# Attention inner loop: full-height score and value matmuls, PSUM banks alternating per head pair, finer softmax-denominator steps, and a rebuilt schedule for the background work

A Trainium2 kernel in raw Bass for eight cores, reviewed for correctness before it was run.

## The reference

~~~python
import numpy as np
import jax
import jax.numpy as jnp
def _softmax(x, axis=-1):
    return jax.nn.softmax(x, axis=axis)
def _gelu(x):
    return jax.nn.gelu(x, approximate=True)
def _silu(x):
    return jax.nn.silu(x)
def _sigmoid(x):
    return jax.nn.sigmoid(x)
def _layernorm(x, axis=-1, eps=1e-5):
    m = jnp.mean(x, axis=axis, keepdims=True)
    v = jnp.var(x, axis=axis, keepdims=True)
    return (x - m) / jnp.sqrt(v + eps)
def _scatter_add(tgt, idx, src, axis=0):
    return tgt.at[idx].add(src)
def _segment_sum(src, seg, n):
    return jax.ops.segment_sum(src, seg, n)
kernel_name = 'mk_seq_postln_d1_jaxref_1024_7bf56a'
def setup_inputs(seed: int = 0):
    np.random.seed(seed)
    _w = jnp.asarray
    def _L0_attn_setup():
        import jax, jax.numpy as jnp
        import numpy as np
        B, S, D = (2, 2048, 1024)
        H = 16
        DH = D // H
        DR = 16
        SD = DH - DR
        DC = 128
        ROPE_SCALE = 40.0
        def _rotary_cos_sin(seq_len):
            inv_freq = 1.0 / 10000.0 ** (jnp.arange(0, DR // 2, 2, dtype=jnp.float32) / (DR // 2))
            t = jnp.arange(seq_len, dtype=jnp.float32) / ROPE_SCALE
            freqs = jnp.einsum('i,j->ij', t, inv_freq)
            emb = jnp.concatenate([freqs, freqs], axis=-1)
            cos = jnp.cos(emb)[None, :, None, :]
            sin = jnp.sin(emb)[None, :, None, :]
            return (cos, sin)
        def _rotate_half(x):
            x1, x2 = jnp.split(x, 2, axis=-1)
            return jnp.concatenate([-x2, x1], axis=-1)
        def _apply_rotary(x, cos, sin):
            half = cos.shape[-1]
            x_rot, x_base = (x[..., :half], x[..., half:])
            x_rot = x_rot * cos + _rotate_half(x_rot) * sin
            return jnp.concatenate([x_rot, x_base], axis=-1)
        key = jax.random.key(seed)
        ks = jax.random.split(key, 18)
        std = 0.02
        p = {'h': jax.random.normal(ks[0], (B, S, D), dtype=jnp.float32), 'W_dkv': jax.random.normal(ks[1], (D, DC), dtype=jnp.float32) * std, 'b_dkv': jnp.zeros((DC,), dtype=jnp.float32), 'W_dq': jax.random.normal(ks[2], (D, DC), dtype=jnp.float32) * std, 'b_dq': jnp.zeros((DC,), dtype=jnp.float32), 'W_uk': jax.random.normal(ks[3], (DC, H * SD), dtype=jnp.float32) * std, 'b_uk': jnp.zeros((H * SD,), dtype=jnp.float32), 'W_uv': jax.random.normal(ks[4], (DC, H * DH), dtype=jnp.float32) * std, 'b_uv': jnp.zeros((H * DH,), dtype=jnp.float32), 'W_uq': jax.random.normal(ks[5], (DC, H * SD), dtype=jnp.float32) * std, 'b_uq': jnp.zeros((H * SD,), dtype=jnp.float32), 'W_qr': jax.random.normal(ks[6], (DC, H * DR), dtype=jnp.float32) * std, 'b_qr': jnp.zeros((H * DR,), dtype=jnp.float32), 'W_kr': jax.random.normal(ks[7], (D, H * DR), dtype=jnp.float32) * std, 'b_kr': jnp.zeros((H * DR,), dtype=jnp.float32), 'W_o': jax.random.normal(ks[8], (H * DH, D), dtype=jnp.float32) * std, 'b_o': jnp.zeros((D,), dtype=jnp.float32)}
        return p
    _L0_attn_in = _L0_attn_setup()
    def _L0_ffn_setup():
        import jax, jax.numpy as jnp
        import numpy as np
        INT4_QMAX = 7.0
        def simulate_quantize_int4(w):
            scale = jnp.max(jnp.abs(w)) / INT4_QMAX
            q = jnp.clip(jnp.round(w / scale), -8.0, 7.0)
            return q * scale
        key = jax.random.key(seed)
        k_x, k_w, k_bias, k_a, k_b = jax.random.split(key, 5)
        d_in, features, rank = (1024, 1024, 16)
        x = jax.random.normal(k_x, (4, 8192, d_in), dtype=jnp.float32)
        kernel = jax.random.normal(k_w, (d_in, features), dtype=jnp.float32)
        bias = jax.random.normal(k_bias, (features,), dtype=jnp.float32)
        a = jax.random.normal(k_a, (d_in, rank), dtype=jnp.float32) * (1.0 / np.sqrt(d_in))
        b = jax.random.normal(k_b, (rank, features), dtype=jnp.float32) * 0.01
        return {'x': x, 'kernel': kernel, 'bias': bias, 'a': a, 'b': b}
    _L0_ffn_in = _L0_ffn_setup()
    _d = {
        "L0_attn_h": _L0_attn_in["h"],
        "L0_attn_W_dkv": _L0_attn_in["W_dkv"],
        "L0_attn_b_dkv": _L0_attn_in["b_dkv"],
        "L0_attn_W_dq": _L0_attn_in["W_dq"],
        "L0_attn_b_dq": _L0_attn_in["b_dq"],
        "L0_attn_W_uk": _L0_attn_in["W_uk"],
        "L0_attn_b_uk": _L0_attn_in["b_uk"],
        "L0_attn_W_uv": _L0_attn_in["W_uv"],
        "L0_attn_b_uv": _L0_attn_in["b_uv"],
        "L0_attn_W_uq": _L0_attn_in["W_uq"],
        "L0_attn_b_uq": _L0_attn_in["b_uq"],
        "L0_attn_W_qr": _L0_attn_in["W_qr"],
        "L0_attn_b_qr": _L0_attn_in["b_qr"],
        "L0_attn_W_kr": _L0_attn_in["W_kr"],
        "L0_attn_b_kr": _L0_attn_in["b_kr"],
        "L0_attn_W_o": _L0_attn_in["W_o"],
        "L0_attn_b_o": _L0_attn_in["b_o"],
        "L0_ffn_kernel": _L0_ffn_in["kernel"],
        "L0_ffn_bias": _L0_ffn_in["bias"],
        "L0_ffn_a": _L0_ffn_in["a"],
        "L0_ffn_b": _L0_ffn_in["b"],
    }
    _x0 = _d["L0_attn_h"]
    _d["L0_attn_h"] = jax.random.normal(jax.random.fold_in(jax.random.key(seed), 1), (8, 4096, 1024), dtype=_x0.dtype)
    del _x0
    return _d
def reference(L0_attn_h, L0_attn_W_dkv, L0_attn_b_dkv, L0_attn_W_dq, L0_attn_b_dq, L0_attn_W_uk, L0_attn_b_uk, L0_attn_W_uv, L0_attn_b_uv, L0_attn_W_uq, L0_attn_b_uq, L0_attn_W_qr, L0_attn_b_qr, L0_attn_W_kr, L0_attn_b_kr, L0_attn_W_o, L0_attn_b_o, L0_ffn_kernel, L0_ffn_bias, L0_ffn_a, L0_ffn_b):
    def _L0_attn_ref(h, W_dkv, b_dkv, W_dq, b_dq, W_uk, b_uk, W_uv, b_uv, W_uq, b_uq, W_qr, b_qr, W_kr, b_kr, W_o, b_o):
        import jax, jax.numpy as jnp
        import numpy as np
        B, S, D = (2, 2048, 1024)
        H = 16
        DH = D // H
        DR = 16
        SD = DH - DR
        DC = 128
        ROPE_SCALE = 40.0
        def _rotary_cos_sin(seq_len):
            inv_freq = 1.0 / 10000.0 ** (jnp.arange(0, DR // 2, 2, dtype=jnp.float32) / (DR // 2))
            t = jnp.arange(seq_len, dtype=jnp.float32) / ROPE_SCALE
            freqs = jnp.einsum('i,j->ij', t, inv_freq)
            emb = jnp.concatenate([freqs, freqs], axis=-1)
            cos = jnp.cos(emb)[None, :, None, :]
            sin = jnp.sin(emb)[None, :, None, :]
            return (cos, sin)
        def _rotate_half(x):
            x1, x2 = jnp.split(x, 2, axis=-1)
            return jnp.concatenate([-x2, x1], axis=-1)
        def _apply_rotary(x, cos, sin):
            half = cos.shape[-1]
            x_rot, x_base = (x[..., :half], x[..., half:])
            x_rot = x_rot * cos + _rotate_half(x_rot) * sin
            return jnp.concatenate([x_rot, x_base], axis=-1)
        bsz, seq, _ = h.shape
        c_kv = h @ W_dkv + b_dkv
        c_q = h @ W_dq + b_dq
        k = (c_kv @ W_uk + b_uk).reshape(bsz, seq, H, SD)
        v = (c_kv @ W_uv + b_uv).reshape(bsz, seq, H, DH)
        q_base = (c_q @ W_uq + b_uq).reshape(bsz, seq, H, SD)
        q_rot = (c_q @ W_qr + b_qr).reshape(bsz, seq, H, DR)
        k_rot = (h @ W_kr + b_kr).reshape(bsz, seq, H, DR)
        cos, sin = _rotary_cos_sin(seq)
        q_rot = _apply_rotary(q_rot, cos, sin)
        k_rot = _apply_rotary(k_rot, cos, sin)
        q = jnp.concatenate([q_base, q_rot], axis=-1)
        k = jnp.concatenate([k, k_rot], axis=-1)
        scores = jnp.einsum('bqhd,bkhd->bhqk', q, k) / jnp.sqrt(jnp.float32(DH))
        attn = jax.nn.softmax(scores, axis=-1)
        out = jnp.einsum('bhqk,bkhd->bqhd', attn, v)
        return out.reshape(bsz, seq, H * DH) @ W_o + b_o
    def _L0_ffn_ref(x, kernel, bias, a, b):
        import jax, jax.numpy as jnp
        import numpy as np
        INT4_QMAX = 7.0
        def simulate_quantize_int4(w):
            scale = jnp.max(jnp.abs(w)) / INT4_QMAX
            q = jnp.clip(jnp.round(w / scale), -8.0, 7.0)
            return q * scale
        w = simulate_quantize_int4(kernel)
        y = jnp.einsum('bsd,df->bsf', x, w) + bias
        lora = jnp.einsum('bsr,rf->bsf', jnp.einsum('bsd,dr->bsr', x, a), b)
        return y + lora
    x = L0_attn_h
    x = _layernorm(x + _L0_attn_ref(x, L0_attn_W_dkv, L0_attn_b_dkv, L0_attn_W_dq, L0_attn_b_dq, L0_attn_W_uk, L0_attn_b_uk, L0_attn_W_uv, L0_attn_b_uv, L0_attn_W_uq, L0_attn_b_uq, L0_attn_W_qr, L0_attn_b_qr, L0_attn_W_kr, L0_attn_b_kr, L0_attn_W_o, L0_attn_b_o), axis=-1)
    x = _layernorm(x + _L0_ffn_ref(x, L0_ffn_kernel, L0_ffn_bias, L0_ffn_a, L0_ffn_b), axis=-1)
    return x
~~~

## The kernel before

This version passed the check below.

Parts that the change does not touch are left out, as marked.

~~~python
import numpy as np
import ml_dtypes
import concourse.bass as bass
import concourse.mybir as mybir
from concourse.bass_utils import run_bass_kernel_spmd
from contextlib import ExitStack
F32 = mybir.dt.float32
BF16 = mybir.dt.bfloat16
AF = mybir.ActivationFunctionType
ALU = mybir.AluOpType
AX = mybir.AxisListType
bfdt = ml_dtypes.bfloat16
D = 1024
H = 16
NP = H // 2
RANK = 16
MAGIC = 12582912.0
def _host_layout(inp, S):
    f32 = np.float32
    W_uq = np.asarray(inp["L0_attn_W_uq"], f32)
    W_uk = np.asarray(inp["L0_attn_W_uk"], f32)
    b_uq = np.asarray(inp["L0_attn_b_uq"], f32)
# ... lines 23 to 75 left out
        W_uv=np.asarray(inp["L0_attn_W_uv"], f32),
        W_o=np.asarray(inp["L0_attn_W_o"], f32),
        W_ffn=np.asarray(inp["L0_ffn_kernel"], f32),
        a_l=np.asarray(inp["L0_ffn_a"], f32),
    )
SEMS = (
    "ld_small", "ld_buv", "ld_wdkv", "ld_wdq", "ld_wkr", "ld_wk", "ld_wuv", "ld_wq", "ld_tail",
    "ld_ht0", "ld_ht1", "ld_ht2", "ld_ht3", "ld_tabk", "ld_tabq", "st_cq0", "st_cq1", "st_rk",
    "ld_krot", "ld_cq", "st_rqa", "st_rqc",
    "ld_qr0", "ld_qr1", "ld_qr2", "ld_qr3", "ld_qr4", "ld_qr5", "ld_qr6", "ld_qr7",
    "ld_rec", "st_wo", "st_wf", "ld_wj0", "ld_wj1", "st_max", "ld_max",
    "ld_wo0", "ld_wo1", "ld_wo2", "ld_wo3", "ld_wf0", "ld_wf1", "ld_wf2", "ld_wf3", "ld_wfk",
    "ld_x0", "ld_x1", "st_x0", "st_x1", "st_out0", "st_out1",
    "ld_xe0", "ld_xe1", "ld_xe2", "ld_xe3", "st_end",
    "init", "bias_in", "x1b_done", "bias_e",
    "mm_ckv", "mm_cq", "mm_kr", "mm_kn", "mm_v", "s_done", "pv_done", "mm_misc",
    "mm_oe", "tr_e", "mm_ze", "mm_fe",
    "ev_ckv", "ev_cq", "ev_kr", "ev_kn", "exp_done", "ln_act", "x1b_e", "x1t_e", "fin_e", "lnr_e",
    "rope_k", "ev_v", "rope_q", "ev_misc", "pv_free", "rec_done", "nrm_done", "ln_dve",
    "wj_free", "wq1", "wqz", "wscl", "add_e", "bn_e", "mv_e", "x1_e", "z_e", "nb_e",
)
def build_program(S):
    NQT = S // 512
    NKC = S // 128
    NSP = S // 512
    NPAIR = NQT * NP
    NG = NPAIR * NKC
    TU = NP * NKC
    LAST = NQT - 1
    nc = bass.Bass("TRN2", target_bir_lowering=False)
    dr = {}
    def din(name, shape, dt=F32):
        dr[name] = nc.dram_tensor(name, list(shape), dt, kind="ExternalInput").ap()
    din("h", (S, D))
    din("hT", (D, S))
    din("W_dkv", (D, 128))
    din("W_dq", (D, 128))
# ... lines 113 to 133 left out
    out_d = nc.dram_tensor("out", [S, D], F32, kind="ExternalOutput").ap()
    def scratch(name, shape, dt):
        return nc.dram_tensor(name, list(shape), dt, kind="Internal").ap()
# ... lines 137 to 150 left out
    X = sbt("X", [128, 2048], F32)
    x1b = sbt("x1b", [128, 1024], BF16)
    wq_sb = sbt("wq_sb", [128, 1024], BF16)
    wqr_sb = sbt("wqr_sb", [128, 256], BF16)
    a_sb = sbt("a_sb", [128, 128], BF16)
    bpad_sb = sbt("bpad_sb", [128, 1024], BF16)
    bo_sb = sbt("bo_sb", [128, 1024], BF16)
    bf_sb = sbt("bf_sb", [128, 1024], BF16)
    ident_sb = sbt("ident_sb", [128, 128], BF16)
    ones_sb = sbt("ones_sb", [128, 32], BF16)
    cq_sb = sbt("cq_sb", [128, 512], BF16)
    cos_sb = sbt("cos_sb", [128, 512], BF16)
    sin_sb = sbt("sin_sb", [128, 512], BF16)
    qra = sbt("qra", [128, 512], BF16)
    qrs = sbt("qrs", [128, 512], BF16)
    qrc = sbt("qrc", [128, 512], BF16)
    rec = sbt("rec", [128, 256], F32)
    rbc = sbt("rbc", [128, 512], F32)
    xs = sbt("xs", [128, 512], F32)
    zb_sb = sbt("zb_sb", [128, 128], BF16)
    bdkv_sb = sbt("bdkv_sb", [128, 1], F32)
    bdq_sb = sbt("bdq_sb", [128, 1], F32)
    bqc_sb = sbt("bqc_sb", [128, NP], F32)
    bkc_sb = sbt("bkc_sb", [128, NP], F32)
    bqr_sb = sbt("bqr_sb", [128, 2], F32)
    bkr_sb = sbt("bkr_sb", [128, 2], F32)
    eps_sb = sbt("eps_sb", [128, 1], F32)
    bns = sbt("bns", [128, 12], F32)
    mv = sbt("mv", [128, 2], F32)
    lnv = sbt("lnv", [128, 1], F32)
    rstd = sbt("rstd", [128, 1], F32)
    gmax = sbt("gmax", [128, 9], F32)
    scl = sbt("scl", [128, 3], F32)
    wjs = sbt("wjs", [128, 4 * 32], F32)
    assert nc.sbuf_bytes_remaining >= 0
    PS = nc.alloc_psum_tensor("PS", [128, 4096], F32)
    PSb = PS.ap().bitcast(BF16)
    def bank(b):
        return PS[:, 512 * b:512 * (b + 1)]
    def Xh(n, half):
        return X[:, 1024 * (n % 2) + 512 * half:1024 * (n % 2) + 512 * (half + 1)]
    def Xt(n):
        return X[:, 1024 * (n % 2):1024 * (n % 2 + 1)]
    def osb_pair(qt, p):
        o = 4096 * (qt % 2) + 512 * p
        return osb[:, o:o + 512]
# ... lines 197 to 205 left out
    wdkv_sb, wdq_sb, wkr_sb = Xb[:, 0:1024], Xb[:, 1024:2048], Xb[:, 2048:4096]
    wk_sb, wuv_sb, buv_sb = Psb[:, 0:1024], Psb[:, 1024:2048], Psb[:, 2048:3072]
    ckv_sb = (Psb[:, 3072:3584], Psb[:, 3584:4096])
    cqst = (x1b[:, 0:512], x1b[:, 512:1024])
    rbcb = rbc.ap().bitcast(BF16)
    kra, krs = rbcb[:, 0:512], rbcb[:, 512:1024]
    krc = rec.ap().bitcast(BF16)
    kcos, ksin = bo_sb[:, 0:512], bf_sb[:, 0:512]
    KsbF = Ksb.ap().bitcast(F32)
    wfk = Ksb[:, 0:8192]
    XE = [KsbF[:, 4096 + 1024 * i:4096 + 1024 * (i + 1)] for i in range(4)]
    x1be = [Vsb[:, 1024 * i:1024 * (i + 1)] for i in range(4)]
    zbe = [Vsb[:, 4096 + 128 * i:4096 + 128 * (i + 1)] for i in range(4)]
    wfk_at = LAST * TU + NKC * 8192 // S
    xe_at = LAST * TU + NKC * 16384 // S
    events = []
    def at(tile, t, st):
        events.append((tile * 256 + t, len(events), st))
    for qt in range(LAST):
        T = qt + 1
        ap_t = {}
        t = 10.0
        for sub in range(4):
            for i in range(8):
                at(T, t, ("o", qt, sub, i // 4, i % 4))
                if sub == 3 and i >= 4:
                    at(T, t + 0.1, ("wf", qt, i % 4))
                t += 2.6
            e = t - 2.6
            at(T, e + 2, ("la", qt, 1, sub))
            at(T, e + 4, ("ap", qt, 1, sub))
            ap_t[sub] = e + 4
            at(T, e + 11.7, ("tr", qt, sub))
        t = 116.0
        for sub in range(4):
            at(T, t, ("z", qt, sub))
            t += 2.7
            for i in range(8):
                at(T, t, ("f", qt, sub, i // 4, i % 4))
                if sub == 3 and i >= 4:
                    at(T, t + 0.1, ("wo", qt, i % 4))
                t += 2.7
            e = t - 2.7
            at(T, e + 2, ("la", qt, 2, sub))
            at(T, e + 4, ("ap", qt, 2, sub))
            ap_t[4 + sub] = e + 4
        for n in range(8):
            at(T, ap_t[n - 2] + 4 if n >= 2 else 1.0 + n, ("xl", qt, 1 + n // 4, n % 4))
    for qt in range(1, NQT):
        T = qt - 1
        at(T, 70.0, ("ql", qt))
        at(T, 99.0, ("qr", qt, 0))
        at(T, 101.0, ("qr", qt, 1))
        at(T, 103.0, ("rope", qt))
        for p in range(3):
            at(T, 106.0 + 2.5 * p, ("qp", qt, p))
        for p in range(3, 7):
            at(T, 222.0 + 4 * (p - 3) + (2 if p == 6 else 0), ("qp", qt, p))
        at(T + 1, 4.0, ("qp", qt, 7))
    for j in range(16):
        t = 16 + 7 * j if j < 8 else 96 + 10 * (j - 8)
        at(0, t, ("wj", j))
        at(0, (16 + 7 * (j - 2) if j < 10 else 96 + 10 * (j - 10)) + 2 if j >= 2 else 0.5, ("wl", j))
    at(0, 82, ("ws", 0))
    for c in range(4):
        at(0, 1.0, ("wo", -1, c))
    events.sort()
    bg_at = {}
    misc_no = {}
    n_misc = 0
    for k in range(2):
        misc_no["qr", 0, k] = n_misc
        n_misc += 1
    for p in range(NP):
        misc_no["qp", 0, p] = n_misc
        n_misc += 1
    for tm, _, st in events:
        g = int(tm) // 256 * TU + int((tm % 256) * TU / 256)
        bg_at.setdefault(min(g, NG - 1), []).append(st)
    for g in sorted(bg_at):
        for st in bg_at[g]:
            if st[0] in ("qr", "qp", "tr", "z") or (st[0] in ("o", "f") and st[4] == 3):
                misc_no[st] = n_misc
                n_misc += 1
    def misc_of(st):
        return misc_no[st[:4] + (3,)] if st[0] in ("o", "f") else misc_no[st]
    def ln_no(qt, ph, sub):
        return 8 * qt + 4 * (ph - 1) + sub
    values_at = {g: [] for g in range(NG + 1)}
    for u in range(NG):
        values_at[min(u + (3 if u % NKC == 0 and u else 2), NG)].append(u)
    ep_at = {}
    for P in range(NPAIR):
        for k, off in enumerate((1, 2, 3, 3, 3 + max(1, NKC // 5))):
            ep_at.setdefault(min((P + 1) * NKC + off, NG), []).append((P, k))
    with ExitStack() as ctx:
        sem = {n: ctx.enter_context(nc.semaphore(n)) for n in SEMS}
        block = ctx.enter_context(nc.Block())
        ld_ht = [sem["ld_ht%d" % b] for b in range(4)]
        st_cq = (sem["st_cq0"], sem["st_cq1"])
        ld_qr = [sem["ld_qr%d" % p] for p in range(8)]
        ld_wj = (sem["ld_wj0"], sem["ld_wj1"])
        ld_wo = [sem["ld_wo%d" % c] for c in range(4)]
        ld_wf = [sem["ld_wf%d" % c] for c in range(4)]
        ld_x = (sem["ld_x0"], sem["ld_x1"])
        st_x = (sem["st_x0"], sem["st_x1"])
        st_out = (sem["st_out0"], sem["st_out1"])
        ld_xe = [sem["ld_xe%d" % i] for i in range(4)]
        @block.sync
        def _(sp):
            for nm, dst in (("ident", ident_sb), ("bdkv", bdkv_sb), ("bdq", bdq_sb),
                            ("bq_cat", bqc_sb), ("bk_cat", bkc_sb),
                            ("bqr_jm", bqr_sb), ("bkr_jm", bkr_sb)):
                sp.dma_start(out=dst[:, :], in_=dr[nm]).then_inc(sem["ld_small"], 16)
            def tables_k(s):
                if s:
                    sp.wait_ge(sem["rope_k"], 5 * s)
                sp.dma_start(out=kcos, in_=dr["cosT"][:, 512 * s:512 * (s + 1)]
                             ).then_inc(sem["ld_tabk"], 16)
                sp.dma_start(out=ksin, in_=dr["sinT"][:, 512 * s:512 * (s + 1)]
                             ).then_inc(sem["ld_tabk"], 16)
            def q_step(st):
                qt, par = st[1], st[1] % 2
                tau = 512 * qt
                if st[0] == "ql":
                    sp.wait_ge(st_cq[par], 16 * (qt // 2 + 1))
                    if qt:
                        sp.wait_ge(sem["mm_misc"], misc_no["qp", qt - 1, 7] + 1)
                        sp.wait_ge(sem["rope_q"], 5 * qt)
                    sp.dma_start(out=cq_sb[:, :], in_=cq_scr[:, tau:tau + 512]
                                 ).then_inc(sem["ld_cq"], 16)
# ... lines 337 to 340 left out
                if st[0] == "rope":
                    sp.wait_ge(sem["ev_misc"], misc_no["qr", qt, 1] + 1)
                    sp.dma_start(out=rotq_scr[128:256, 512 * par:512 * (par + 1)],
                                 in_=qrc[:, :]).then_inc(sem["st_rqc"], 16)
                    sp.wait_ge(sem["rope_q"], 5 * qt + 5)
                    sp.dma_start(out=rotq_scr[0:128, 512 * par:512 * (par + 1)],
                                 in_=qra[:, :]).then_inc(sem["st_rqa"], 16)
                if st[0] == "qp":
                    p = st[2]
                    sp.wait_ge(sem["st_rqc"], 16 * (qt + 1))
                    sp.wait_ge(sem["st_rqa"], 16 * (qt + 1))
                    sp.wait_ge(sem["ev_misc"], misc_no[st] + 1)
                    for r0, hh in ((48, 2 * p), (112, 2 * p + 1)):
                        src = rotq_scr[:, 512 * par:512 * (par + 1)].rearrange(
# ... lines 355 to 360 left out
            for s in range(NSP):
# ... lines 362 to 366 left out
                sp.dma_start(out=cq_scr[:, tau:tau + 512], in_=cqst[s % 2]
                             ).then_inc(st_cq[s % 2], 16)
                sp.wait_ge(sem["rope_k"], 5 * s + 5)
                sp.dma_start(out=rotk_scr[0:128, tau:tau + 512], in_=kra
                             ).then_inc(sem["st_rk"], 16)
                if s + 1 < NSP:
                    tables_k(s + 1)
                if s == 1:
                    q_step(Q0[0])
                sp.wait_ge(sem["st_rk"], 32 * (s + 1))
                sp.wait_ge(sem["ev_kn"], 8 * (s + 1))
                for r0, odd in ((48, 0), (112, 1)):
                    src = rotk_scr[:, tau:tau + 512].rearrange(
                        "(bj p two) c -> bj p two c", p=NP, two=2)[:, :, odd, :]
                    dst = Ksb[r0:r0 + 16, 0:NP * S].rearrange("r (p c) -> r p c", c=S)[
                        :, :, tau:tau + 512]
                    sp.dma_start(out=dst, in_=src).then_inc(sem["ld_krot"], 16)
                if s == 2:
                    for st in Q0[1:]:
                        q_step(st)
            def ep_step(P, k):
                if k == 3:
                    sp.wait_ge(sem["rec_done"], 2 * (P + 1))
                    if P:
                        sp.wait_ge(sem["nrm_done"], P)
                    for hh in range(2):
                        for q in range(2):
                            for r in range(2):
                                sp.dma_start(
                                    out=rbc[64 * hh + 32 * r:64 * hh + 32 * (r + 1),
                                            256 * q:256 * (q + 1)],
                                    in_=rec[64 * hh + 32 * q:64 * hh + 32 * (q + 1), :]
                                ).then_inc(sem["ld_rec"], 16)
            def tail_step(st):
                if st[0] == "xl":
                    qt, ph, sub = st[1:]
                    n = ln_no(qt, ph, sub)
                    if n < 2:
                        sp.wait_ge(sem["wqz"], 8)
                    elif (n - 2) % 8 < 4:
                        sp.wait_ge(st_x[n % 2], 16 * (2 * ((n - 2) // 8) + (n - 2) % 4 // 2 + 1))
# ... lines 408 to 416 left out
                if st[0] == "ap":
                    qt, ph, sub = st[1:]
                    n = ln_no(qt, ph, sub)
                    sp.wait_ge(sem["ln_dve"], 4 * n + 4)
                    if ph == 1:
                        sp.dma_start(out=x1_scr[128 * sub:128 * (sub + 1), :], in_=Xt(n)
# ... lines 423 to 469 left out
            for i in range(4):
                for hf in range(2):
                    sp.wait_ge(sem["fin_e"], 2 * i + hf + 1)
                    sp.dma_start(out=out_d[512 * LAST + 128 * i:512 * LAST + 128 * (i + 1),
                                           512 * hf:512 * (hf + 1)],
                                 in_=XE[i][:, 512 * hf:512 * (hf + 1)]).then_inc(sem["st_end"], 16)
            sp.wait_ge(st_out[0], 16 * 2 * LAST)
            sp.wait_ge(st_out[1], 16 * 2 * LAST)
            sp.wait_ge(sem["st_end"], 16 * 8)
        @block.gpsimd
        def _(gp):
# ... lines 481 to 516 left out
            for half in range(2):
# ... lines 518 to 520 left out
                ).then_inc(sem["st_wo"], 16)
            gp.wait_ge(sem["rope_k"], 5 * NSP)
            gp.dma_start(out=bo_sb[:, :], in_=dr["b_o"].partition_broadcast(128)
                         ).then_inc(sem["ld_tail"], 16)
# ... lines 525 to 564 left out
            gp.wait_ge(sem["pv_done"], NG)
            gp.memset(Vsb[:, 4096:4608], 0.0).then_inc(sem["init"], 1)
            for i in range(4):
                gp.wait_ge(ld_xe[i], 16)
                gp.wait_ge(sem["ld_tail"], 64)
                gp.tensor_tensor(XE[i], XE[i], bo_sb[:, :], op=ALU.add).then_inc(sem["bias_e"], 1)
            for i in range(4):
                gp.wait_ge(sem["x1_e"], i + 1)
                gp.tensor_tensor(XE[i], XE[i], bf_sb[:, :], op=ALU.add).then_inc(sem["bias_e"], 1)
        @block.tensor
        def _(pe):
            def q_step(st):
                qt = st[1]
                n = misc_no[st] if st[0] != "rope" else 0
                if st[0] == "qr":
                    blk = st[2]
                    if blk == 0:
                        pe.wait_ge(sem["ld_cq"], 16 * (qt + 1))
                        if qt == 0:
                            pe.wait_ge(sem["ld_wq"], 32)
                            pe.wait_ge(sem["ev_v"], 24)
                    if n:
                        pe.wait_ge(sem["ev_misc"], n)
                    pe.matmul(bank(7), wqr_sb[:, 128 * blk:128 * (blk + 1)], cq_sb[:, :]
                              ).then_inc(sem["mm_misc"], 1)
                if st[0] == "qp":
                    p = st[2]
                    pe.wait_ge(sem["ev_misc"], n)
                    pe.matmul(bank(7), wq_sb[:, 128 * p:128 * (p + 1)], cq_sb[:, :]
                              ).then_inc(sem["mm_misc"], 1)
            for s in range(NSP):
# ... lines 596 to 628 left out
                if s == 3:
                    pe.wait_ge(sem["ev_misc"], 10)
                for k in range(8):
                    if 8 * s + k >= 2:
# ... lines 633 to 636 left out
                    if 8 * s + k >= 2:
                        pe.wait_ge(sem["ev_v"], 8 * s + k - 1)
                    pe.matmul(bank(6 + half), ckv[:, 128 * i:128 * (i + 1)],
                              wuv_sb[:, 512 * half:512 * (half + 1)]).then_inc(sem["mm_v"], 1)
# ... lines 641 to 645 left out
            def tail_step(st):
                qt = st[1]
                if st[0] == "o":
                    sub, half, c2 = st[2:]
                    if c2 == 0:
                        pe.wait_ge(sem["ev_misc"], misc_of(st))
                    for c in (2 * c2, 2 * c2 + 1):
                        if sub == 0 and half == 0:
                            pe.wait_ge(sem["nrm_done"], NP * qt + c + 1)
                            if c % 2 == 0:
                                pe.wait_ge(ld_wo[c2], 16 * (qt + 1))
# ... lines 657 to 661 left out
                if st[0] == "tr":
                    sub = st[2]
                    pe.wait_ge(sem["ev_misc"], misc_no[st])
                    pe.wait_ge(sem["x1b_done"], 4 * qt + sub + 1)
                    for c in range(8):
# ... lines 667 to 669 left out
                if st[0] == "z":
                    sub = st[2]
                    pe.wait_ge(sem["ev_misc"], misc_no[st])
                    if qt == 0 and sub == 0:
                        pe.wait_ge(sem["ld_tail"], 64)
# ... lines 675 to 678 left out
                if st[0] == "f":
                    sub, half, c2 = st[2:]
                    if c2 == 0:
                        pe.wait_ge(sem["ev_misc"], misc_of(st))
                    if sub == 0 and half == 0:
                        pe.wait_ge(ld_wf[c2], 16 * (qt + 1))
# ... lines 685 to 689 left out
                        pe.matmul(bank(7), zb_sb[:, :], bpad_sb[:, 512 * half:512 * (half + 1)],
                                  start=False, stop=True).then_inc(sem["mm_misc"], 1)
            def scores(g):
                qt, p, kc = g // TU, (g // NKC) % NP, g % NKC
                b0 = 1024 * (g % 2)
                if g == 0:
                    pe.wait_ge(sem["ev_ckv"], NSP)
                    pe.wait_ge(sem["ev_cq"], NSP)
                    pe.wait_ge(sem["ev_kr"], 2 * NSP)
                    pe.wait_ge(sem["ev_kn"], 8 * NSP)
                    pe.wait_ge(sem["ev_v"], 8 * NSP)
                    pe.wait_ge(sem["ld_krot"], 32 * NSP)
                if g >= 2:
                    pe.wait_ge(sem["exp_done"], g - 1)
                if kc == 0:
                    pe.wait_ge(ld_qr[p], 32 * (qt + 1))
                for hh in range(2):
                    rows = slice(64 * hh, 64 * (hh + 1))
                    for j in range(4):
                        k0 = S * p + 128 * kc + 32 * j
                        m = pe.matmul(PS[32 * j:32 * (j + 1), b0 + 512 * hh:b0 + 512 * (hh + 1)],
                                      Ksb[rows, k0:k0 + 32], Qsb[rows, 512 * p:512 * (p + 1)],
                                      tile_position=(64 * hh, 32 * j))
                m.then_inc(sem["s_done"], 1)
            def values(g):
                P, p, kc = g // NKC, (g // NKC) % NP, g % NKC
                first, last = kc == 0, kc == NKC - 1
                p0 = 1024 * (g % 4)
                pe.wait_ge(sem["exp_done"], g + 1)
                for r in range(2):
                    rows = slice(64 * r, 64 * (r + 1))
                    b0 = 2048 + 512 * r
                    if first and P:
                        pe.wait_ge(sem["pv_free"], 3 * P - 2 + r)
                    for j in range(4):
                        v0 = 1024 * kc + 128 * p + 32 * j
                        pe.matmul(PS[32 * j:32 * (j + 1), b0:b0 + 512], Vsb[rows, v0:v0 + 32],
                                  Psb[rows, p0 + 512 * (j // 2):p0 + 512 * (j // 2 + 1)],
                                  start=first, stop=last, tile_position=(64 * r, 32 * j))
                if kc % 2 == 0:
                    return
                if g == 1:
                    pe.wait_ge(sem["init"], 3)
                if kc == 1 and P:
                    pe.wait_ge(sem["pv_free"], 3 * P)
                for u in (g - 1, g):
                    for j in range(4):
                        p0 = 1024 * (u % 4) + 256 * j
                        m = pe.matmul(PS[32 * j:32 * (j + 1), 3072:3328], ones_sb[:, :],
                                      Psb[:, p0:p0 + 256], start=u % NKC == 0, stop=u % NKC == NKC - 1)
                m.then_inc(sem["pv_done"], 2)
            for g in range(NG):
                scores(g)
                for u in values_at[g]:
                    values(u)
                for st in bg_at.get(g, ()):
                    if st[0] in ("qr", "qp"):
                        q_step(st)
                    else:
                        tail_step(st)
            for u in values_at[NG]:
                values(u)
            pe.wait_ge(sem["exp_done"], NG)
            pe.wait_ge(sem["ev_misc"], n_misc)
            for i in range(4):
                for half in range(2):
                    for c in range(8):
                        if i == 0 and half == 0:
                            pe.wait_ge(sem["nrm_done"], NP * LAST + c + 1)
                            if c % 2 == 0:
                                pe.wait_ge(ld_wo[c // 2], 16 * (LAST + 1))
                        m = pe.matmul(bank(2 * i + half), osb_tok(LAST, i, c),
                                      wbuf[:, 1024 * c + 512 * half:1024 * c + 512 * (half + 1)],
                                      start=(c == 0), stop=(c == 7))
                    m.then_inc(sem["mm_oe"], 1)
            def turn(i):
                pe.wait_ge(sem["x1b_e"], i + 1)
                pe.wait_ge(sem["add_e"], 2 * i + 2)
                for c in range(8):
                    t = pe.transpose(PSb[:, 2048 * i + 128 * c:2048 * i + 128 * (c + 1)],
# ... lines 770 to 799 left out
        def _(act):
# ... lines 801 to 826 left out
            def tail_step(st):
                if st[0] == "la":
                    n = ln_no(*st[1:])
                    act.wait_ge(sem["ln_dve"], 4 * n + 3)
                    act.activation(lnv[:, :], mv[:, 1:2], AF.Ln, bias=eps_sb[:, 0:1]
                                   ).then_inc(sem["ln_act"], 1)
# ... lines 833 to 835 left out
            for g in range(NG):
# ... lines 837 to 841 left out
                act.activation(Psb[:, 1024 * (g % 4):1024 * (g % 4 + 1)],
                               PS[:, 1024 * (g % 2):1024 * (g % 2 + 1)],
                               AF.Exp, scale=0.125).then_inc(sem["exp_done"], 1)
                for st in bg_at.get(g, ()):
                    tail_step(st)
            cell = [wjs[:, 32 * i:32 * (i + 1)] for i in range(4)]
            def inv_std(i, ph):
                c0 = 16 * ph
                n = 4 * ph + i
# ... lines 851 to 877 left out
        def _(dve):
            def rotate(a, sw, cos, sin, name, n0):
                dve.tensor_copy(sw[0:64, :], a[64:128, :]).then_inc(sem[name], 1)
                dve.tensor_copy(sw[64:128, :], a[0:64, :]).then_inc(sem[name], 1)
                dve.wait_ge(sem[name], n0 + 2)
                dve.tensor_tensor(a, a, cos, op=ALU.mult).then_inc(sem[name], 1)
                dve.tensor_tensor(sw, sw, sin, op=ALU.mult).then_inc(sem[name], 1)
                dve.wait_ge(sem[name], n0 + 4)
                dve.tensor_tensor(a, a, sw, op=ALU.add).then_inc(sem[name], 1)
            def q_step(st):
                qt = st[1]
                if st[0] == "qr":
                    blk = st[2]
                    dve.wait_ge(sem["mm_misc"], misc_no[st] + 1)
                    if qt:
                        dve.wait_ge(sem["st_rqc" if blk else "st_rqa"], 16 * qt)
                    if qt == 0 and blk == 0:
                        dve.wait_ge(sem["ld_small"], 16 * 7)
                    dve.tensor_scalar((qrc if blk else qra)[:, :], bank(7), bqr_sb[:, blk:blk + 1],
                                      None, op0=ALU.add).then_inc(sem["ev_misc"], 1)
                if st[0] == "rope":
                    dve.wait_ge(sem["ld_tabq"], 32 * (qt + 1))
                    dve.wait_ge(sem["ev_misc"], misc_no["qr", qt, 0] + 1)
                    if qt:
                        dve.wait_ge(sem["rope_q"], 5 * qt)
                    rotate(qra[:, :], qrs[:, :], cos_sb[:, :], sin_sb[:, :], "rope_q", 5 * qt)
                if st[0] == "qp":
                    p = st[2]
                    dve.wait_ge(sem["mm_misc"], misc_no[st] + 1)
                    if qt:
                        dve.wait_ge(sem["s_done"], ((qt - 1) * NP + p + 1) * NKC)
                    dve.tensor_scalar(Qsb[:, 512 * p:512 * (p + 1)], bank(7), bqc_sb[:, p:p + 1],
                                      None, op0=ALU.add).then_inc(sem["ev_misc"], 1)
            for s in range(NSP):
                dve.wait_ge(sem["ev_kr"], 2 * s + 1)
                dve.wait_ge(sem["ld_tabk"], 32 * (s + 1))
                if s:
                    dve.wait_ge(sem["rope_k"], 5 * s)
                rotate(kra, krs, kcos, ksin, "rope_k", 5 * s)
                if s == 0:
                    dve.wait_ge(sem["ld_buv"], 16)
                for k in range(8):
                    i, half = k // 2, k % 2
                    dve.wait_ge(sem["mm_v"], 8 * s + k + 1)
                    v0 = 1024 * (4 * s + i) + 512 * half
                    dve.tensor_tensor(Vsb[:, v0:v0 + 512], bank(6 + half),
                                      buv_sb[:, 512 * half:512 * (half + 1)], op=ALU.add
                                      ).then_inc(sem["ev_v"], 1)
                if s == 2:
                    q_step(("qr", 0, 0))
                    q_step(("qr", 0, 1))
                    q_step(("rope", 0))
                    for p in range(NP):
                        q_step(("qp", 0, p))
            def ep_step(P, k):
                qt, p = P // NP, P % NP
                if k == 0:
                    dve.wait_ge(sem["pv_done"], (P + 1) * NKC)
                    if P:
                        dve.wait_ge(sem["nrm_done"], P)
                    dve.tensor_copy(xs[:, :], bank(4)).then_inc(sem["pv_free"], 1)
                    dve.wait_ge(sem["pv_free"], 3 * P + 1)
                    dve.tensor_tensor(xs[:, :], bank(5), xs[:, :], op=ALU.add
                                      ).then_inc(sem["pv_free"], 1)
                    if P:
                        dve.wait_ge(sem["ld_rec"], 128 * P)
                    dve.tensor_copy(rec[:, :], PS[:, 3072:3328]).then_inc(sem["pv_free"], 1)
                if k in (1, 2):
                    if k == 1:
                        dve.wait_ge(sem["pv_free"], 3 * P + 3)
                    cols = slice(128 * (k - 1), 128 * k)
                    dve.reciprocal(rec[:, cols], rec[:, cols]).then_inc(sem["rec_done"], 1)
                if k == 4:
                    dve.wait_ge(sem["ld_rec"], 128 * (P + 1))
                    if qt >= 2 and p == 0:
                        dve.wait_ge(sem["mm_misc"], misc_no["f", qt - 2, 3, 1, 3] + 1)
                    dve.tensor_tensor(osb_pair(qt, p), xs[:, :], rbc[:, :], op=ALU.mult
                                      ).then_inc(sem["nrm_done"], 1)
            def stats(n, half):
                dve.wait_ge(sem["ln_dve"], 4 * n + half)
                dve.bn_stats(bns[:, 6 * half:6 * (half + 1)], Xh(n, half)).then_inc(sem["ln_dve"], 1)
                if half:
                    dve.wait_ge(sem["ln_dve"], 4 * n + 2)
                    dve.bn_aggr(mv[:, :], bns[:, :]).then_inc(sem["ln_dve"], 1)
            def tail_step(st):
                if st[0] in ("o", "f") and st[4] == 3:
                    qt, sub, half = st[1:4]
                    n = ln_no(qt, 1 if st[0] == "o" else 2, sub)
                    m = misc_of(st)
                    dve.wait_ge(sem["mm_misc"], m + 1)
                    dve.wait_ge(sem["bias_in"], n + 1)
                    dve.tensor_tensor(Xh(n, half), bank(7), Xh(n, half), op=ALU.add
                                      ).then_inc(sem["ev_misc"], 1)
                    dve.wait_ge(sem["ev_misc"], m + 1)
                    stats(n, half)
                if st[0] == "ap":
                    n = ln_no(*st[1:])
                    dve.wait_ge(sem["ln_act"], 2 * n + 2)
                    dve.tensor_scalar(Xt(n), Xt(n), mv[:, 0:1], rstd[:, 0:1], op0=ALU.subtract,
                                      op1=ALU.mult).then_inc(sem["ln_dve"], 1)
                if st[0] == "tr":
                    qt, sub = st[1:]
                    dve.wait_ge(sem["mm_misc"], misc_no[st] + 1)
                    dve.tensor_copy(osb_sub(qt, sub),
                                    PSb[:, 7168:8192].rearrange("p (c t) -> p c t", t=128)
                                    ).then_inc(sem["ev_misc"], 1)
                if st[0] == "z":
                    qt, sub = st[1:]
                    dve.wait_ge(sem["mm_misc"], misc_no[st] + 1)
                    if qt == 0 and sub == 0:
                        dve.wait_ge(sem["init"], 3)
                    dve.tensor_copy(zb_sb[0:16, :], PS[0:16, 3584:3712]).then_inc(sem["ev_misc"], 1)
                if st[0] == "wj":
                    j = st[1]
# ... lines 992 to 999 left out
                    if j >= 8:
                        dve.wait_ge(sem["wscl"], 4)
                        dve.tensor_scalar(Xt(j), Xt(j), scl[:, 2:3], MAGIC, op0=ALU.mult,
                                          op1=ALU.add).then_inc(sem["wq1"], 1)
                        dve.wait_ge(sem["wq1"], j - 7)
                        if j == 8:
# ... lines 1006 to 1009 left out
                        dve.tensor_scalar(x1b[:, :], Xt(j), MAGIC, scl[:, 1:2], op0=ALU.subtract,
                                          op1=ALU.mult).then_inc(sem["wqz"], 1)
                if st[0] == "ws":
                    dve.wait_ge(sem["ld_max"], 16)
# ... lines 1014 to 1016 left out
                    dve.tensor_scalar(scl[:, 1:2], scl[:, 0:1], float(np.float32(1.0 / 7.0)), None,
                                      op0=ALU.mult).then_inc(sem["wscl"], 1)
                    dve.wait_ge(sem["wscl"], 3)
                    dve.reciprocal(scl[:, 2:3], scl[:, 1:2]).then_inc(sem["wscl"], 1)
# ... lines 1021 to 1028 left out
            cell = [wjs[:, 32 * i:32 * (i + 1)] for i in range(4)]
            def add_stats(i, ph):
                c0 = 16 * ph
                for half in range(2):
                    n = 8 * ph + 2 * i + half
                    hs = slice(512 * half, 512 * (half + 1))
                    dve.wait_ge(sem["mm_fe" if ph else "mm_oe"], 2 * i + half + 1)
                    dve.wait_ge(sem["bias_e"], 4 * ph + i + 1)
                    dve.tensor_tensor(XE[i][:, hs], bank(2 * i + half), XE[i][:, hs], op=ALU.add
                                      ).then_inc(sem["add_e"], 1)
                    dve.wait_ge(sem["add_e"], add_no[ph, i, half] + 1)
                    dve.bn_stats(cell[i][:, c0 + 6 * half:c0 + 6 * (half + 1)], XE[i][:, hs]
                                 ).then_inc(sem["bn_e"], 1)
                dve.wait_ge(sem["bn_e"], 2 * (4 * ph + i) + 2)
                dve.bn_aggr(cell[i][:, c0 + 12:c0 + 14], cell[i][:, c0:c0 + 12]
                            ).then_inc(sem["mv_e"], 1)
            add_no = {}
            def neg_mean(i, ph):
                c0 = 16 * ph
                n = 4 * ph + i
# ... lines 1049 to 1053 left out
            def norm1(i):
                dve.wait_ge(sem["x1b_e"], i + 1)
                dve.tensor_scalar(XE[i], XE[i], cell[i][:, 12:13], cell[i][:, 15:16],
                                  op0=ALU.subtract, op1=ALU.mult).then_inc(sem["x1_e"], 1)
            def z_copy(i):
                dve.wait_ge(sem["mm_ze"], i + 1)
# ... lines 1060 to 1083 left out
def kernel(**inputs):
    h_all = np.asarray(inputs["L0_attn_h"], np.float32)
    B, S, _ = h_all.shape
# ... lines 1087 to 1099 left out
~~~

## The change

The change cuts the number of TensorE instructions in the attention loop. Scores use one 128-column matmul per head, and values contract all 128 keys at once instead of two 64-row halves. Each head pair accumulates into bank 4 or bank 5 by parity, so the normalising multiply reads PSUM directly and the `xs` staging tile and its add disappear. The reciprocal is cut into four short steps. The projection, output and FFN work that shares bank 7 is laid out from one ordered list per query tile, on even slots, opposite the odd slots that hold the value matmuls.

~~~diff
--- before.py
+++ after.py
@@ -90,9 +90,9 @@
     "init", "bias_in", "x1b_done", "bias_e",
     "mm_ckv", "mm_cq", "mm_kr", "mm_kn", "mm_v", "s_done", "pv_done", "mm_misc",
     "mm_oe", "tr_e", "mm_ze", "mm_fe",
     "ev_ckv", "ev_cq", "ev_kr", "ev_kn", "exp_done", "ln_act", "x1b_e", "x1t_e", "fin_e", "lnr_e",
-    "rope_k", "ev_v", "rope_q", "ev_misc", "pv_free", "rec_done", "nrm_done", "ln_dve",
+    "rope_k", "ev_v", "rope_q", "ev_misc", "den_free", "rec_done", "nrm_done", "ln_dve",
     "wj_free", "wq1", "wqz", "wscl", "add_e", "bn_e", "mv_e", "x1_e", "z_e", "nb_e",
 )
 def build_program(S):
     NQT = S // 512
@@ -165,9 +165,8 @@
     qrs = sbt("qrs", [128, 512], BF16)
     qrc = sbt("qrc", [128, 512], BF16)
     rec = sbt("rec", [128, 256], F32)
     rbc = sbt("rbc", [128, 512], F32)
-    xs = sbt("xs", [128, 512], F32)
     zb_sb = sbt("zb_sb", [128, 128], BF16)
     bdkv_sb = sbt("bdkv_sb", [128, 1], F32)
     bdq_sb = sbt("bdq_sb", [128, 1], F32)
     bqc_sb = sbt("bqc_sb", [128, NP], F32)
@@ -220,49 +219,60 @@
     xe_at = LAST * TU + NKC * 16384 // S
     events = []
     def at(tile, t, st):
         events.append((tile * 256 + t, len(events), st))
-    for qt in range(LAST):
-        T = qt + 1
-        ap_t = {}
-        t = 10.0
-        for sub in range(4):
-            for i in range(8):
-                at(T, t, ("o", qt, sub, i // 4, i % 4))
-                if sub == 3 and i >= 4:
-                    at(T, t + 0.1, ("wf", qt, i % 4))
-                t += 2.6
-            e = t - 2.6
-            at(T, e + 2, ("la", qt, 1, sub))
-            at(T, e + 4, ("ap", qt, 1, sub))
-            ap_t[sub] = e + 4
-            at(T, e + 11.7, ("tr", qt, sub))
-        t = 116.0
-        for sub in range(4):
-            at(T, t, ("z", qt, sub))
-            t += 2.7
-            for i in range(8):
-                at(T, t, ("f", qt, sub, i // 4, i % 4))
-                if sub == 3 and i >= 4:
-                    at(T, t + 0.1, ("wo", qt, i % 4))
-                t += 2.7
-            e = t - 2.7
-            at(T, e + 2, ("la", qt, 2, sub))
-            at(T, e + 4, ("ap", qt, 2, sub))
-            ap_t[4 + sub] = e + 4
-        for n in range(8):
-            at(T, ap_t[n - 2] + 4 if n >= 2 else 1.0 + n, ("xl", qt, 1 + n // 4, n % 4))
-    for qt in range(1, NQT):
-        T = qt - 1
-        at(T, 70.0, ("ql", qt))
-        at(T, 99.0, ("qr", qt, 0))
-        at(T, 101.0, ("qr", qt, 1))
-        at(T, 103.0, ("rope", qt))
-        for p in range(3):
-            at(T, 106.0 + 2.5 * p, ("qp", qt, p))
-        for p in range(3, 7):
-            at(T, 222.0 + 4 * (p - 3) + (2 if p == 6 else 0), ("qp", qt, p))
-        at(T + 1, 4.0, ("qp", qt, 7))
+    for T in range(NQT):
+        qt, nx = T - 1, T + 1
+        tail, more = T > 0, nx < NQT
+        seq = []
+        if tail:
+            seq.append((4, ("qp", T, 7)))
+            for sub in range(4):
+                for half in range(2):
+                    for i in range(4):
+                        seq.append((8, ("o", qt, sub, half, i)))
+                    if sub and half == 0:
+                        seq.append((0, ("tr", qt, sub - 1)))
+        if more:
+            for k in range(2):
+                seq.append((106, ("qr", nx, k)))
+            seq.append((112, ("qp", nx, 0)))
+            seq.append((112, ("qp", nx, 1)))
+        if tail:
+            seq.append((114, ("tr", qt, 3)))
+        if more:
+            seq.append((112, ("qp", nx, 2)))
+        if tail:
+            for sub in range(4):
+                seq.append((122, ("z", qt, sub)))
+                for i in range(8):
+                    seq.append((122, ("f", qt, sub, i // 4, i % 4)))
+        if more:
+            for p in range(3, 7):
+                seq.append((32 * p + 34, ("qp", nx, p)))
+        when = {}
+        t = 0.0
+        for lo, st in seq:
+            t = max(t, lo)
+            when[st] = 2 * int(t / 2 + 0.5)
+            at(T, when[st], st)
+            t += 2.8
+        if more:
+            at(T, 70.0, ("ql", nx))
+            at(T, when["qr", nx, 1] + 1, ("rope", nx))
+        if tail:
+            ap_t = []
+            for ph, kind in ((1, "o"), (2, "f")):
+                for sub in range(4):
+                    e = when[kind, qt, sub, 1, 3]
+                    at(T, e + 2, ("la", qt, ph, sub))
+                    at(T, e + 4, ("ap", qt, ph, sub))
+                    ap_t.append(e + 4)
+            for i in range(4):
+                at(T, when["o", qt, 3, 1, i] + 0.1, ("wf", qt, i))
+                at(T, when["f", qt, 3, 1, i] + 0.1, ("wo", qt, i))
+            for n in range(8):
+                at(T, ap_t[n - 2] + 4 if n >= 2 else 1.0 + n, ("xl", qt, 1 + n // 4, n % 4))
     for j in range(16):
         t = 16 + 7 * j if j < 8 else 96 + 10 * (j - 8)
         at(0, t, ("wj", j))
         at(0, (16 + 7 * (j - 2) if j < 10 else 96 + 10 * (j - 10)) + 2 if j >= 2 else 0.5, ("wl", j))
@@ -290,14 +300,11 @@
     def misc_of(st):
         return misc_no[st[:4] + (3,)] if st[0] in ("o", "f") else misc_no[st]
     def ln_no(qt, ph, sub):
         return 8 * qt + 4 * (ph - 1) + sub
-    values_at = {g: [] for g in range(NG + 1)}
-    for u in range(NG):
-        values_at[min(u + (3 if u % NKC == 0 and u else 2), NG)].append(u)
     ep_at = {}
     for P in range(NPAIR):
-        for k, off in enumerate((1, 2, 3, 3, 3 + max(1, NKC // 5))):
+        for k, off in enumerate((1, 2, 3, 4, 5, 5, 5 + max(1, NKC // 6))):
             ep_at.setdefault(min((P + 1) * NKC + off, NG), []).append((P, k))
     with ExitStack() as ctx:
         sem = {n: ctx.enter_context(nc.semaphore(n)) for n in SEMS}
         block = ctx.enter_context(nc.Block())
@@ -384,10 +391,10 @@
                 if s == 2:
                     for st in Q0[1:]:
                         q_step(st)
             def ep_step(P, k):
-                if k == 3:
-                    sp.wait_ge(sem["rec_done"], 2 * (P + 1))
+                if k == 5:
+                    sp.wait_ge(sem["rec_done"], 4 * (P + 1))
                     if P:
                         sp.wait_ge(sem["nrm_done"], P)
                     for hh in range(2):
                         for q in range(2):
@@ -704,52 +711,48 @@
                 if kc == 0:
                     pe.wait_ge(ld_qr[p], 32 * (qt + 1))
                 for hh in range(2):
                     rows = slice(64 * hh, 64 * (hh + 1))
-                    for j in range(4):
-                        k0 = S * p + 128 * kc + 32 * j
-                        m = pe.matmul(PS[32 * j:32 * (j + 1), b0 + 512 * hh:b0 + 512 * (hh + 1)],
-                                      Ksb[rows, k0:k0 + 32], Qsb[rows, 512 * p:512 * (p + 1)],
-                                      tile_position=(64 * hh, 32 * j))
+                    k0 = S * p + 128 * kc
+                    m = pe.matmul(PS[:, b0 + 512 * hh:b0 + 512 * (hh + 1)],
+                                  Ksb[rows, k0:k0 + 128], Qsb[rows, 512 * p:512 * (p + 1)],
+                                  tile_position=(64 * hh, 0))
                 m.then_inc(sem["s_done"], 1)
             def values(g):
-                P, p, kc = g // NKC, (g // NKC) % NP, g % NKC
-                first, last = kc == 0, kc == NKC - 1
-                p0 = 1024 * (g % 4)
-                pe.wait_ge(sem["exp_done"], g + 1)
-                for r in range(2):
-                    rows = slice(64 * r, 64 * (r + 1))
-                    b0 = 2048 + 512 * r
-                    if first and P:
-                        pe.wait_ge(sem["pv_free"], 3 * P - 2 + r)
+                P, p = g // NKC, (g // NKC) % NP
+                b0 = 2048 + 512 * (P % 2)
+                first, last = g % NKC == 0, g % NKC == NKC - 2
+                if first and P >= 2:
+                    pe.wait_ge(sem["nrm_done"], P - 1)
+                for u in (g, g + 1):
+                    pe.wait_ge(sem["exp_done"], u + 1)
+                    p0 = 1024 * (u % 4)
                     for j in range(4):
-                        v0 = 1024 * kc + 128 * p + 32 * j
-                        pe.matmul(PS[32 * j:32 * (j + 1), b0:b0 + 512], Vsb[rows, v0:v0 + 32],
-                                  Psb[rows, p0 + 512 * (j // 2):p0 + 512 * (j // 2 + 1)],
-                                  start=first, stop=last, tile_position=(64 * r, 32 * j))
-                if kc % 2 == 0:
-                    return
-                if g == 1:
+                        v0 = 1024 * (u % NKC) + 128 * p + 32 * j
+                        pe.matmul(PS[32 * j:32 * (j + 1), b0:b0 + 512], Vsb[:, v0:v0 + 32],
+                                  Psb[:, p0 + 512 * (j // 2):p0 + 512 * (j // 2 + 1)],
+                                  start=first and u == g, stop=last and u > g)
+                if g == 0:
                     pe.wait_ge(sem["init"], 3)
-                if kc == 1 and P:
-                    pe.wait_ge(sem["pv_free"], 3 * P)
-                for u in (g - 1, g):
+                if first and P:
+                    pe.wait_ge(sem["den_free"], P)
+                for u in (g, g + 1):
                     for j in range(4):
                         p0 = 1024 * (u % 4) + 256 * j
                         m = pe.matmul(PS[32 * j:32 * (j + 1), 3072:3328], ones_sb[:, :],
-                                      Psb[:, p0:p0 + 256], start=u % NKC == 0, stop=u % NKC == NKC - 1)
+                                      Psb[:, p0:p0 + 256], start=first and u == g,
+                                      stop=last and u > g)
                 m.then_inc(sem["pv_done"], 2)
             for g in range(NG):
                 scores(g)
-                for u in values_at[g]:
-                    values(u)
+                if g % 2 and g >= 3:
+                    values(g - 3)
                 for st in bg_at.get(g, ()):
                     if st[0] in ("qr", "qp"):
                         q_step(st)
                     else:
                         tail_step(st)
-            for u in values_at[NG]:
-                values(u)
+            values(NG - 2)
             pe.wait_ge(sem["exp_done"], NG)
             pe.wait_ge(sem["ev_misc"], n_misc)
             for i in range(4):
                 for half in range(2):
@@ -933,26 +936,20 @@
                 qt, p = P // NP, P % NP
                 if k == 0:
                     dve.wait_ge(sem["pv_done"], (P + 1) * NKC)
                     if P:
-                        dve.wait_ge(sem["nrm_done"], P)
-                    dve.tensor_copy(xs[:, :], bank(4)).then_inc(sem["pv_free"], 1)
-                    dve.wait_ge(sem["pv_free"], 3 * P + 1)
-                    dve.tensor_tensor(xs[:, :], bank(5), xs[:, :], op=ALU.add
-                                      ).then_inc(sem["pv_free"], 1)
-                    if P:
                         dve.wait_ge(sem["ld_rec"], 128 * P)
-                    dve.tensor_copy(rec[:, :], PS[:, 3072:3328]).then_inc(sem["pv_free"], 1)
-                if k in (1, 2):
+                    dve.tensor_copy(rec[:, :], PS[:, 3072:3328]).then_inc(sem["den_free"], 1)
+                if 1 <= k <= 4:
                     if k == 1:
-                        dve.wait_ge(sem["pv_free"], 3 * P + 3)
-                    cols = slice(128 * (k - 1), 128 * k)
+                        dve.wait_ge(sem["den_free"], P + 1)
+                    cols = slice(64 * (k - 1), 64 * k)
                     dve.reciprocal(rec[:, cols], rec[:, cols]).then_inc(sem["rec_done"], 1)
-                if k == 4:
+                if k == 6:
                     dve.wait_ge(sem["ld_rec"], 128 * (P + 1))
                     if qt >= 2 and p == 0:
                         dve.wait_ge(sem["mm_misc"], misc_no["f", qt - 2, 3, 1, 3] + 1)
-                    dve.tensor_tensor(osb_pair(qt, p), xs[:, :], rbc[:, :], op=ALU.mult
+                    dve.tensor_tensor(osb_pair(qt, p), bank(4 + P % 2), rbc[:, :], op=ALU.mult
                                       ).then_inc(sem["nrm_done"], 1)
             def stats(n, half):
                 dve.wait_ge(sem["ln_dve"], 4 * n + half)
                 dve.bn_stats(bns[:, 6 * half:6 * (half + 1)], Xh(n, half)).then_inc(sem["ln_dve"], 1)
~~~

## The check

The check is the build for the chip, then a run in the instruction-level simulator with its race detector on. The run must end, and the outputs must be finite and agree with the reference within bounds. The ways it can end:

A. it passes
B. a data race: two accesses to the same memory (SBUF, PSUM or DRAM) that nothing orders, a PSUM bank conflict among them
C. a semaphore race: a wait that different increments can meet, or an increment or clear that is not ordered with a wait and can change what the wait sees
D. deadlock or hang: instructions wait on each other for ever, whether the build finds the cycle, the simulator stops, or the run times out
E. NaN or inf turns up in an output or on the way
F. wrong values: finite, but they differ from the reference by more than the check allows
G. a read of memory that was never written or still holds another tile's data, or an access out of bounds
H. the build refuses the kernel: no space, an operand or instruction that the hardware rules do not allow, or a check of the builder such as low-precision accumulation
I. the chip stops the program with an error

## The review, before the run

S is 4096, so NKC=32, TU=256, NQT=8, NPAIR=64 and NG=2048. One schedule unit equals one slot `g`.

**Banks 4/5.** PE writes `bank(4 + P%2)`. DVE reads it at k=6, after its k=0 wait `pv_done >= (P+1)*NKC`. That increment sits on the last denominator matmul, behind all value matmuls of the pair. Reuse two pairs later waits for `nrm_done >= P-1`, which means pair P-2 has been normalised. P=0 and P=1 need only the prologue evacuations that `scores(0)` awaits. While DVE reads one bank, PE writes the other. The final `mm_oe` matmuls reach banks 4–6 only after all eight `nrm_done` waits of the last tile.

**Bank 6 and `rec`.** The next pair's denominator waits `den_free >= P`. The copy into `rec` waits `ld_rec >= 128*P`, which is eight DMAs of 16 per pair. The reciprocals add four to `rec_done`, and SP waits `4*(P+1)`. `rbc` is still guarded by `nrm_done >= P`. The dropped `nrm_done` wait at k=0 protected only `xs`.

**Value calls.** Odd `g >= 3` calls `values(g-3)`, covering 0, 2, …, NG-4, and the final call covers NG-2. `pv_done` reaches each even count at the same slot as before. The ACT guard on the four `Psb` slots is not shown, but it therefore keeps its meaning. PE at slot g needs at most exp(g-2). exp(g) needs a value pair issued no later than slot g-1. No cycle arises.

**Accumulation flags.** `start` is set once per quadrant, at `first and u == g`. `stop` is set on the second chunk of the last pair. Each quadrant of a bank holds one group at a time.

**Scores.** The two row tiles write different banks. `k0:k0+128` is the same key range as the four old slices. Value matmuls without `tile_position` have the form the denominator matmuls already used.

**Bank 7 order.** An `o` or `f` group of four must not be split. `seq` is serial and steps by 2.8, so rounding to even slots preserves order without ties. `tr` enters only after a complete half.

For tiles 1–6:
- `qp(T,7)` is at 4 and the `o` work spans 8–104.
- `tr` falls at 42, 66, 92 and 118.
- `qr` is at 106 and 108, and `rope` at 109.
- `qp` 0–2 fall at 112, 114 and 120.
- `z`/`f` spans 124–222, and `qp` 3–6 span 224–232.

Nothing spills past 256, and the last tile ends its `f` at 220.

**Order inside the tail.** `ap` of phase 1 falls at 32, 56, 82 and 108. Each precedes its own `tr`. Each also precedes the next `stats`, whose `ln_dve >= 4*n` wait needs that `ap`; the next half-0 evacuations are at 38, 64 and 90. `x1b` is transposed before the following `ap`. The last normalisation of a tile is at slot 10, and the `o` step that needs it is at 16.

**Q overwrite.** In tile 0, `qp` 3–6 run at 130, 162, 194 and 226, two slots past the `s_done` thresholds 128, 160, 192 and 224. Later tiles run them later still. `ql` at 70 follows `qp(T,7)` at 4.

**End of loop.** For P=63 every step is clipped to NG and appended in order k=0..6, so DVE and SP still interleave correctly.

**Numerics.** The sums are the same with fewer partial adds. The multiply has one PSUM and one SBUF input, which the Trainium skill (PSUM page) allows.

**Least trust.** The 64-row by 128-column score tile with an explicit `tile_position=(64 * hh, 0)` has no visible precedent here. TensorE row tiling in the Trainium skill supports it. After that come unseen ACT, SP and GpSimd waits tied to event order.

A 86%, B 4%, C 1%, D 4%, E 0.5%, F 2%, G 0.5%, H 2%, I 0%

Forecast: A

## The result

The version passed the check. It also gave the right result on a Trainium2 chip.

## Which parts matter

Each of these was run through the same check:

- the change without its part at lines 294 to 389 (from `values_at = {g: [] for g in range(NG + 1)}`) of the kernel before: failed with a data race ("RaceCondition: Single-core race (core 0) / READ(rec) without proper synchronization with prior op WRITE(rec) which is DVE instruction #126, but this READ is only synchronized with DVE instructions through #125. The current op is SDMA packets on HWDGE queue of SP (qSPDynamicHW) engines 0,1,2,3,4,5,6,7,8,9,10,11,12,13,14,15 (#89 on engine 0). / Prior Instruction I-36304 : DVE Reciprocal out=[dt.float32@rec_set+128:[[256, 128], [1, 64]]] in=[dt.float32@rec_set+128:[[256, 128], [1, 64]]]  update:S[rec_done]++1")

## Why

The shape is S=4096, so NKC=32, TU=256, NPAIR=64 and NG=2048. The check and a Trainium2 run both passed. One run with a part left out speaks to one handover; the rest is reading.

**`rec` between DVE and SP.** This is the place that evidence decides. DVE now takes four reciprocals per pair, `cols = slice(64 * (k - 1), 64 * k)`, and each adds one to `rec_done`. SP issues its copies at `if k == 5:` after `sp.wait_ge(sem["rec_done"], 4 * (P + 1))`.

The run without the part from `values_at` on kept the old SP step, which is `if k == 3:` with a wait for `2 * (P + 1)`. For P=0 that wait is 2. It is met after columns 0–63 and 64–127, so nothing orders the DMA's read of columns 128–255 after DVE's writes of them.

The report agrees. The unordered write is `rec_set+128` with 64 elements, columns 128–191, which is the third reciprocal. The DMA is ordered with DVE through #125 and the write is #126. For P=1 the old wait of 4 would already be met by pair 0's reciprocals. In that run `ep_at` also had no k=6, so the multiply that raises `nrm_done` was never scheduled. The race was reported first.

**`rec` the other way.** The next copy into `rec` waits `dve.wait_ge(sem["ld_rec"], 128 * P)`, eight DMAs of 16 per pair. The dropped `nrm_done` wait at k=0 protected `xs`, which is gone.

**Banks 4 and 5.** PE writes `b0 = 2048 + 512 * (P % 2)` and DVE multiplies straight from `bank(4 + P % 2)`. Pair P reuses the bank of pair P-2, and `pe.wait_ge(sem["nrm_done"], P - 1)` means that pair P-2 has been normalised. The multiply sits at offset 5+5=10 of the next pair, while the first rewrite of the bank is issued 35 slots after that pair's start, since `values(g)` is called at slot g+3. A wait one lower, or one bank without the parity, would let PE overwrite sums that DVE still has to read (not run).

**Accumulation.** Of banks 4 to 6, each bank and quadrant that a pair uses gets one `start` for that pair, `first and u == g`, and one `stop`. Leaving out `u == g` would restart the sum at the second chunk and drop the first (not run). Contracting all 128 rows removes the old need for two banks for two row tiles. The score matmuls still use two row tiles, but `b0 + 512 * hh` keeps them in different banks.

**`Psb` slots.** Odd slots call `values(g - 3)`, so the calls cover 0, 2, …, 2044, and the last call covers 2046. `pv_done` reaches each even count at the same slot as with the old `values_at`, so waits that use it keep their meaning. What ACT waits on before it rewrites a `Psb` slot is in lines left out.

**Bank 7.** `seq` is walked serially with `t += 2.8` and rounded to even slots, so groups of four `o` or `f` steps stay whole. `tr` enters only after a complete half. `qp` 3–6 start no earlier than `32 * p + 34`, past the `s_done` threshold 32(p+1). Placed far earlier, DVE would hold in `qp` for scores that PE has not issued, while a later bank-7 step of PE could wait for that `qp`'s `ev_misc` (not run).

The evidence does not test the new schedule, the score tiles or the bank parity separately, and the left-out run does not separate `ep_at` from the SP step.

## On a chip

This version also gave the right result on a Trainium2 chip, so little is left open about its values. The Trainium skill's PSUM page says that two engines on one bank and quadrant at once raise an error and can corrupt data, which depends on timing; for banks 4 to 6 in the loop, avoiding it rests on the `pv_done`, `nrm_done` and `den_free` waits in the code. Nothing shown gives the speed.

## The review in hindsight

The forecast was right. The deciding step was following each producer and consumer pair with counts. "The reciprocals add four to `rec_done`, and SP waits `4*(P+1)`" is exactly the agreement that the left-out run breaks. The reuse of banks 4 and 5 was closed the same way, by "Reuse two pairs later waits for `nrm_done >= P-1`".

The order of trust differed from what the run exercised. The review put the score tile with `tile_position=(64 * hh, 0)` lowest and passed the `rec` handover in one sentence. The runs show that handover to be sensitive, but they do not test the score tile on its own, so the ranking is not refuted. It also marked the ACT guard on `Psb` as unseen and argued from `pv_done` keeping its slots and from the slot by which exp(g) needs its value pair, which is as far as the printed code goes.

## What to carry to other kernels

When a step is cut into more pieces that each raise a semaphore, recount every wait on it: here four reciprocals against a wait for two left a DMA's read of the third piece's columns unordered with their write. Move the step number of the consumer, its wait count and the table that schedules the steps together. When a staging tile is replaced by alternating PSUM banks, name the wait that orders the last read of a bank before its next write.
